# A change to a kernel

A Trainium2 kernel in raw Bass. Each change is traced through the code before it is run; then its result is given, and at the end why.

## The inputs

The reference program's inputs, by name, type and shape:

~~~text
x: float32 [4, 512, 512]
ctx_512: float32 [4, 512, 128]
L0_xattn_W_k: float32 [128, 128]
L0_xattn_b_k: float32 [128]
L0_xattn_ln_gamma: float32 [512]
L0_xattn_ln_beta: float32 [512]
L0_ffn_Wg: float32 [8, 512]
L0_ffn_W1: float32 [8, 352, 512]
L0_ffn_W2: float32 [8, 352, 512]
L0_ffn_W3: float32 [8, 512, 352]
~~~

## The kernel

This version passes the check below. Parts that the changes do not touch are left out, as marked.

~~~python
from contextlib import ExitStack
import numpy as np
import concourse.bass as bass
from concourse import mybir
ALU = mybir.AluOpType
ACT = mybir.ActivationFunctionType
F32, F16, BF16, I32, U32 = mybir.dt.float32, mybir.dt.float16, mybir.dt.bfloat16, mybir.dt.int32, mybir.dt.uint32
AX = mybir.AxisListType
P = 128
B, N, D = 4, 512, 512
C = 128
E, H = 8, 352
T = B * N
TPB = N // P
G = T // P
DC = D // P
HCH = [(0, 128), (128, 128), (256, 96)]
HC = len(HCH)
TOPK = 2
NT = (TOPK * T + E * (P - 1)) // P
# ... lines 21 to 23 left out
NTHR = T // P
W12N, W3N = DC * 2 * H, HC * D
WH = W12N // 2
EARLY = 2
# ... lines 28 to 38 stand in the diff
WSCALE = 2.0 ** 15
def wait(eng, sem, value):
    if isinstance(value, int) and value <= 0:
        return
    eng.wait_ge(sem, value)
def build(nc, x, xT, ctxT, wkT, bk, gamma, beta, wgT, w12, w3, out):
    ctx = ExitStack()
    with ctx:
        def sb(name, shape, dt=F32):
            return ctx.enter_context(nc.sbuf_tensor(name, shape, dt))
        def sem(name):
            return ctx.enter_context(nc.semaphore(name))
# ... lines 51 to 54 left out
        wst = [Wp[:, (e + 1) * 2 * W12N:(e + 2) * 2 * W12N].bitcast(F32) for e in range(E)]
        stage = sb("stage", [P, DC * N + T])
        w3p = [stage[:, o:o + W3N].bitcast(F16) for o in (0, DC * N)]
        xT_s = stage[:, 0:DC * N]
        ctx_s = stage[:, DC * N:DC * N + T]
        wjunk = Wp[:, 0:WH].bitcast(BF16)
        x_s = [W3[:, g * D:(g + 1) * D] if g < G - TPB else stage[:, DC * N + (g - G + TPB) * D:DC * N + (g - G + TPB + 1) * D]
               for g in range(G)]
        wk_s = sb("wk_s", [P, C])
        bk_s = sb("bk_s", [P, 1])
        wg_s = sb("wg_s", [P, DC, E])
        gam_s = sb("gam_s", [P, N])
        beta_s = sb("beta_s", [P, N])
        ng_s = sb("ng_s", [P, 3, ROW])
        kv_s = sb("kv_s", [P, N])
        kvg_s = sb("kvg_s", [P, N])
        kvj_s = sb("kvj_s", [P, TPB, C])
        G_s = sb("G_s", [P, C])
        oT_s = sb("oT_s", [P, N])
        prod_s = sb("prod_s", [P, N])
        L_s = sb("L_s", [P, 2, N])
# ... lines 76 to 82 left out
        ones16 = sb("ones16", [P, P], F16)
        iota = sb("iota", [P, P])
        thr = sb("thr", [P, NTHR])
        tok1 = sb("tok1", [P, G])
# ... lines 87 to 91 left out
        spare_v = sb("spare_v", [1, 16])
# ... lines 93 to 119 left out
        einv = sb("einv", [P, 2])
        xsum = sb("xsum", [P, 2])
        xneg = sb("xneg", [P, 2])
        ssq = sb("ssq", [P, 2])
# ... lines 124 to 130 stand in the diff
        edl = sb("edl", [P, G])
        wden = sb("wden", [P, G])
        wrow = sb("wrow", [P, G, 4])
        oh = sb("oh", [P, G, TOPK, E], F16)
# ... lines 135 to 139 left out
        pick = sb("pick", [P, TPB * TOPK, E])
# ... lines 141 to 146 left out
        csum = sb("csum", [P, B, E], F16)
# ... lines 148 to 150 left out
        posi = sb("posi", [P, G * TOPK], I32)
        qi = sb("qi", [P, G * TOPK], I32)
        ri = sb("ri", [P, G * TOPK], I32)
        qf = sb("qf", [P, G * TOPK], F16)
        rf = sb("rf", [P, G * TOPK], F16)
        steps8 = sb("steps8", [P, P, TPB * TOPK], F16)
        tok16 = sb("tok16", [P, G, TOPK], F16)
# ... lines 158 to 162 left out
        COLS = TPB * TOPK
        oh_r = xT_s[:, 0:P * COLS].bitcast(F16).rearrange("p (a r c) -> p a r c", r=P, c=COLS)
        oh_c = xT_s[:, P * COLS:2 * P * COLS].bitcast(F16).rearrange("p (a r c) -> p a r c", r=P, c=COLS)
        cmp_t = beta_s[:, 0:NQ * E].rearrange("p (t e) -> p t e", e=E)
# ... lines 167 to 172 left out
        hT = [n_s[:, k, 0:HC * P].bitcast(F16).rearrange("p (k c m) -> p k (c m)", k=2, m=P) for k in range(2)]
        ym = [oT_s[:, :], kvj_s[:, :, :].rearrange("p a n -> p (a n)")]
        wm = sb("wm", [P, 2])
        wsel = sb("wsel", [P, 2])
# ... lines 177 to 183 stand in the diff
        s_xT = sem("s_xT")
        s_xl = [sem(f"s_xl{g}") for g in range(G)]
        s_w = [sem(f"s_wl{i}") for i in range(E)]
        s_w3 = [sem(f"s_w3_{i}") for i in range(E)]
        s_wq, s_wqp, s_wsum, s_wmax, s_wrs, s_wsc, s_wrec, s_winv = [
            sem(n) for n in ("s_wq", "s_wqp", "s_wsum", "s_wmax", "s_wrs", "s_wsc", "s_wrec", "s_winv")]
        s_hi, s_lo, s_raw = sem("s_hi"), sem("s_lo"), sem("s_raw")
        s_w3q, s_w3qp, s_w3s, s_w3r, s_w3sc, s_w3rec, s_yinv, s_yt = [
            sem(n) for n in ("s_w3q", "s_w3qp", "s_w3s", "s_w3r", "s_w3sc", "s_w3rec", "s_yinv", "s_yt")]
        s_w3h, s_w3l = sem("s_w3h"), sem("s_w3l")
        s_stn = [sem(f"s_stn{i}") for i in range(4)]
        s_wst = sem("s_wst")
        s_zr = sem("s_zr")
        s_ngam = sem("s_ngam")
        s_kvp, s_kv, s_kneg, s_kvc, s_kvjp, s_kvj = [sem(n) for n in ("s_kvp", "s_kv", "s_kneg", "s_kvc", "s_kvjp", "s_kvj")]
        s_Gp, s_G, s_op, s_o, s_ogp, s_prod, s_mp, s_msq, s_kvg = [
            sem(n) for n in ("s_Gp", "s_G", "s_op", "s_o", "s_ogp", "s_prod", "s_mp", "s_msq", "s_kvg")]
# ... lines 201 to 208 stand in the diff
                             "s_sel", "s_tabT", "s_gp", "s_et", "s_eoff", "s_esp", "s_jcol")]
        s_idx = sem("s_idx")
        s_ng = [sem(f"s_ng{i}") for i in range(3)]
        s_mTp, s_mT, s_ml, s_ap, s_a, s_bp, s_h, s_hTp, s_hT, s_hl, s_yp, s_y, s_ws, s_wm = [
            sem(n) for n in ("s_mTp", "s_mT", "s_ml", "s_ap", "s_a", "s_bp", "s_h", "s_hTp", "s_hT", "s_hl", "s_yp", "s_y", "s_ws", "s_wm")]
        s_sct = sem("s_sct")
        NCONST = 21
        def hold(eng, site, *waits):
            for s, v in waits:
                wait(eng, s, v)
            if all(isinstance(v, int) for _, v in waits):
                return
            if eng is nc.vector or eng.engine == nc.vector.engine:
                eng.memset(spare_v[:, site:site + 1], 0.0)
            else:
                eng.tensor_tensor(spare_p[0:1, site:site + 1], half[0:1, :], half[0:1, :], ALU.add)
        def real(b):
            return 0 <= b < B
# ... lines 227 to 231 left out
        def score_bank(g):
            return bank[2 + g % 3] if g > G - TPB else bank[7]
        def ring_free(eng, q):
            eng.wait_ge(s_eoff, 3)
            eng.wait_ge(s_op, B)
# ... lines 237 to 241 left out
        def _(eng):
# ... lines 243 to 245 left out
            def load_x(g):
                eng.dma_start(x_s[g], xrows[g]).then_inc(s_xl[g], 16)
            def load_xT(b):
                eng.wait_ge(s_op, b)
# ... lines 250 to 268 stand in the diff
            def slot(s):
                g = s + XAHEAD
                if TPB < g < G:
# ... lines 272 to 277 stand in the diff
                if row(s - 1):
                    g = s - 1
                    eng.wait_ge(s_x1, g + 1)
                    eng.dma_start(orows[bass.ds(g, 1)].rearrange("a p d -> (a p) d"), x_s[g]).then_inc(s_xl[g], 16)
                    eng.wait_ge(s_n, g + 1)
                    eng.dma_start(nrows[bass.ds(g, 1), :, 0:D].rearrange("a p d -> (a p) d"), n_t[g % 4]).then_inc(s_stn[g % 4], 16)
            def router_store(part):
                g0, g1 = PART[part], PART[part + 1]
                eng.wait_ge(s_w2, part + 1)
                eng.wait_ge(s_wi, g1 // TPB)
                eng.dma_start(nrows[bass.ds(g0, g1 - g0), :, D:ROW].rearrange("g p k -> p g k"),
                              wrow[:, bass.ds(g0, g1 - g0), :]).then_inc(s_wst, 16)
# ... lines 290 to 297 left out
        def _(eng):
            eng.memset(ones16[:, :], 1.0).then_inc(s_const, 1)
# ... lines 300 to 312 left out
            for dst, step, n, first, mul in ((iota, 1, P, 0, 0), (thr, P, NTHR, 0, 0), (tok1, P, G, 1, 1), (dump1, 0, 1, T + 1, 1),
                                             (ecode, NTHR, E, 0, 0), (epart, 0, E, 0, 1)):
                eng.iota(dst[:, :], [[step, n]], base=first, channel_multiplier=mul,
# ... lines 316 to 324 left out
            def scale(g):
# ... lines 326 to 329 left out
            def norm(g):
                k = g % 2
                eng.wait_ge(s_sq, g + 1)
                eng.tensor_tensor(vd[:, k:k + 1], ssq[:, k:k + 1], inv_d[:, :], ALU.mult).then_inc(s_vd, 1)
                eng.wait_ge(s_vd, g + 1)
                eng.tensor_tensor(vr[:, k:k + 1], vd[:, k:k + 1], eps_x[:, :], ALU.add).then_inc(s_vr, 1)
                eng.wait_ge(s_vr, g + 1)
                wait(eng, s_n, g - 1)
                eng.tensor_tensor(rstd[:, k:k + 1], vr[:, k:k + 1], half[:, :], ALU.pow).then_inc(s_rs, 1)
                hold(eng, 0, (s_rs, g + 1), (s_stn[g % 4], 16 * (g // 4)), (s_nTp, g - 3))
# ... lines 340 to 346 stand in the diff
                cols = bass.ds(b * TPB, TPB)
                eng.wait_ge(s_ti, TPB * (b + 1) + 1)
                pair = slice(b % 2 * TPB, (b % 2 + 1) * TPB)
                eng.tensor_tensor(dlt[:, cols], top[:, pair, 1], top[:, pair, 0], ALU.subtract).then_inc(s_dl, 1)
            def router_weights(part):
                g0, g1 = PART[part], PART[part + 1]
                cols = slice(g0, g1)
                eng.wait_ge(s_ed, part + 1)
                eng.tensor_tensor(wden[:, cols], edl[:, cols], ones[:, 0:g1 - g0], ALU.add).then_inc(s_wd, 1)
                eng.wait_ge(s_wd, part + 1)
                w1 = wrow[:, cols, 0:1].rearrange("p g a -> p (g a)")
                w2 = wrow[:, cols, 1:2].rearrange("p g a -> p (g a)")
                eng.tensor_tensor(w1, wden[:, cols], mone[:, 0:1].to_broadcast([P, g1 - g0]), ALU.pow).then_inc(s_w1, 1)
                eng.wait_ge(s_w1, part + 1)
                eng.tensor_tensor(w2, edl[:, cols], w1, ALU.mult).then_inc(s_w2, 1)
            def first_low():
                eng.wait_ge(s_hi, 1)
                eng.tensor_scalar(wst[0][:, 0:WH], wst[0][:, 0:WH], wscale[:, 0:1], None, ALU.mult).then_inc(s_raw, 1)
                eng.wait_ge(s_raw, 1)
                eng.tensor_tensor(Wp[:, W12N:W12N + WH], wst[0][:, 0:WH], Wp[:, 0:WH], ALU.subtract).then_inc(s_lo, 1)
            def weight_root():
                eng.wait_ge(s_wmax, 1)
                eng.tensor_tensor(wrs[:, :], wsum[:, :], half[:, 0:1].to_broadcast([P, E]), ALU.pow).then_inc(s_wrs, 1)
            def slot(s):
                b = batch_at(s, 3, -2)
                if b is not None:
                    router_gap(b)
                if row(s + 1):
                    scale(s + 1)
                b = batch_at(s, 0, 1)
                if b is not None:
# ... lines 378 to 380 left out
                if s == 13:
                    eng.wait_ge(s_mp, B)
# ... lines 383 to 393 left out
            eng.wait_ge(s_idx, 1)
# ... lines 395 to 409 left out
            eng.tensor_tensor(w3rs[:, :], w3sum[:, :], half[:, 0:1].to_broadcast([P, E]), ALU.pow).then_inc(s_w3r, 1)
            for g in range(G):
                eng.wait_ge(s_xl[g], 32)
            eng.wait_ge(s_idx, 2)
# ... lines 414 to 420 left out
        def _(eng):
            eng.wait_ge(s_const, 5)
            eng.activation(spare_a[:, 0:1], half[:, :], ACT.Exp)
            def kv_evac(b):
# ... lines 425 to 427 left out
                eng.activation(kv_s[:, :], bank[0][:, :], ACT.Identity, bias=bk_s[:, 0:1], accum_out=ksum[:, 0:1]).then_inc(s_kv, 1)
            def kvj_evac(b):
# ... lines 430 to 432 left out
                eng.activation(kvj_s[:, :, :].rearrange("p a n -> p (a n)"), bank[1][:, :], ACT.Copy).then_inc(s_kvj, 1)
            def o_evac(b):
# ... lines 435 to 437 left out
                eng.activation(oT_s[:, :], bank[1][:, :], ACT.Copy).then_inc(s_o, 1)
            def scaled(g):
# ... lines 440 to 443 left out
                eng.activation(L_s[:, k, :], bank[2 + g % 3][:, :], ACT.Copy, scale=alpha[:, k:k + 1]).then_inc(s_T, 1)
            def turned(g):
                eng.wait_ge(s_nTp, g + 1)
                eng.wait_ge(s_scp, g + 1)
                eng.activation(nT_s[:, g % 2, :], bank[6][:, :], ACT.Copy).then_inc(s_nT, 1)
            def weigh(g):
# ... lines 450 to 452 left out
                eng.activation(L_s[:, k, :], L_s[:, k, :], ACT.Exp, scale=-1.0, bias=lmin[:, k:k + 1],
                               accum_out=esum[:, k:k + 1]).then_inc(s_E, 1)
            def spread(g):
                k = g % 2
                eng.wait_ge(s_xn, g + 1)
                wait(eng, s_vd, g - 1)
                wait(eng, s_sq, g)
                eng.activation(junk[:, :], x_s[g], ACT.Square, bias=xneg[:, k:k + 1],
                               accum_out=ssq[:, k:k + 1]).then_inc(s_sq, 1)
            def slot(s):
# ... lines 463 to 470 left out
                if b is not None:
                    kv_evac(b)
                b = batch_at(s, 3, 2)
                if b is not None:
                    kvj_evac(b)
                if row(s - 1):
                    spread(s - 1)
                if row(s + 1):
                    weigh(s + 1)
# ... lines 480 to 489 stand in the diff
                wait(eng, s_w3q, k)
                if k == 0:
                    eng.wait_ge(s_wq, 2 * E)
# ... lines 493 to 498 stand in the diff
                eng.activation(edl[:, g0:g1], dlt[:, g0:g1], ACT.Exp).then_inc(s_ed, 1)
            def squares(k, h):
                eng.wait_ge(s_w[k], 16)
                wait(eng, s_wq, 2 * k + h)
                eng.activation(wjunk, wst[k][:, h * WH:(h + 1) * WH], ACT.Square,
                               accum_out=wsq[:, k, h:h + 1]).then_inc(s_wq, 1)
            def w12_high(k, h):
                if k >= E:
                    return
                eng.wait_ge(s_wsc, 1)
                if k == 0:
                    eng.wait_ge(s_w3q, 2)
                wait(eng, s_lo, 2 * k - 1)
# ... lines 512 to 537 stand in the diff
            eng.activation(spare_a[:, 1:2], half[:, :], ACT.Silu)
            for k in range(4, E):
                w3_square(k)
            def mT_evac(t):
                if t < NT:
                    eng.wait_ge(s_mTp, t + 1)
                    wait(eng, s_bp, t - 1)
                    eng.activation(nTm[t % 2][:, 0:D], bank[5][:, :], ACT.Copy, scale=NSCALE).then_inc(s_mT, 1)
            def w3_high(t, e, c):
                if t < NT:
                    wait(eng, s_yp, t - 1)
                    eng.activation(w3p[t % 2][:, c * D:(c + 1) * D], W3[:, bass.ds(e * W3N + c * D, D)], ACT.Copy,
                                   scale=w3sc[:, bass.ds(e, 1)]).then_inc(s_w3h, 1)
            def tile(t):
                r, e = t % 2, None
                if t < NT:
# ... lines 554 to 556 left out
                    eng.activation(act_a[r], bank[r][:, 0:H], ACT.Silu, scale=winv[:, bass.ds(e, 1)]).then_inc(s_a, 1)
                if t > 0:
                    eng.wait_ge(s_hTp, t)
                    wait(eng, s_yp, t - 2)
                    eng.activation(hT[1 - r][:, 0, :], bank[6][:, 0:HC * P], ACT.Copy).then_inc(s_hT, 1)
# ... lines 562 to 564 left out
                w12_high(t + EARLY, 0)
# ... lines 566 to 569 left out
                w12_high(t + EARLY, 1)
                if t > 0:
# ... lines 572 to 574 left out
                    eng.activation(ym[1 - r], ybank(t - 1)[:, :], ACT.Copy, scale=wm[:, 1 - r:2 - r]).then_inc(s_y, 1)
            eng.wait_ge(s_et, 1)
            eng.wait_ge(s_tab, B)
# ... lines 578 to 581 left out
            w12_high(1, 0)
            w12_high(1, 1)
# ... lines 584 to 587 left out
        def _(eng):
            def centre_keys(b):
                eng.wait_ge(s_kv, b + 1)
                eng.tensor_scalar(kneg[:, :], ksum[:, :], -1.0 / N, None, ALU.mult).then_inc(s_kneg, 1)
                eng.wait_ge(s_kneg, b + 1)
                eng.tensor_scalar(kv_s[:, :], kv_s[:, :], kneg[:, 0:1], None, ALU.add).then_inc(s_kvc, 1)
            def gram_copy(b):
                eng.wait_ge(s_Gp, b + 1)
                wait(eng, s_ogp, b)
                eng.tensor_scalar(G_s[:, :], bank[0][:, 0:C], 1.0 / N, None, ALU.mult).then_inc(s_G, 1)
            def square_in(b):
# ... lines 599 to 601 left out
                eng.tensor_tensor(prod_s[:, :], bank[0][:, :], oT_s[:, :], ALU.mult).then_inc(s_prod, 1)
            def mean_square(b):
                eng.wait_ge(s_mp, b + 1)
                eng.tensor_scalar(msq[:, :], bank[1][:, 0:TPB], N * SEPS * XEPS, None, ALU.add).then_inc(s_msq, 1)
            def x_stats(g):
# ... lines 607 to 609 left out
                hold(eng, 3, (s_bn, g + 1))
                eng.bn_aggr(mv[:, k, :], bn[:, k, :]).then_inc(s_mv, 1)
            def scale_in(g):
# ... lines 613 to 616 left out
                eng.tensor_scalar(va[:, k:k + 1], mv[:, k, 1:2], N * SEPS, msq[:, i:i + 1], ALU.mult, ALU.add).then_inc(s_va, 1)
            def classes(q):
                g0, m = q * TPB, TPB
                i0 = g0 % TPB
                eng.wait_ge(s_ti, g0 + m + 1)
                eng.tensor_copy(wrow[:, g0:g0 + m, 2:4], topi[:, i0:i0 + m, 0:2]).then_inc(s_wi, 1)
                eng.wait_ge(s_wi, q + 1)
                eng.tensor_tensor(oh[:, g0:g0 + m, :, :], wrow[:, g0:g0 + m, 2:4, None].to_broadcast([P, m, TOPK, E]),
                                  iota[:, None, None, 0:E].to_broadcast([P, m, TOPK, E]), ALU.is_equal).then_inc(s_oh, 1)
            def class_sums(q):
                g0 = q * TPB
                eng.wait_ge(s_oh, q + 1)
                with nc.allow_low_precision(reason="whole numbers up to 8"):
                    eng.tensor_reduce(csum[:, q, :], oh[:, g0:g0 + TPB, :, :].rearrange("p g k e -> p e (g k)"), AX.X, ALU.add).then_inc(s_cs, 1)
            def places(q):
                g0, m = q * TPB, TPB
                cols = slice(g0 * TOPK, (g0 + m) * TOPK)
                eng.wait_ge(s_rank, q + 1)
                wait(eng, s_pos, q)
                eng.tensor_tensor(pick[:, 0:m * TOPK, :].rearrange("p (g k) e -> p g k e", k=TOPK), oh[:, g0:g0 + m, :, :],
                                  bank[0][:, 0:m * E].rearrange("p (g e) -> p g e", e=E)[:, :, None, :].to_broadcast([P, m, TOPK, E]),
                                  ALU.mult).then_inc(s_pick, 1)
                eng.wait_ge(s_pick, q + 1)
                with nc.allow_low_precision(reason="whole numbers up to 16384"):
                    eng.tensor_reduce(posi[:, cols], pick[:, 0:m * TOPK, :], AX.X, ALU.add).then_inc(s_pos, 1)
                eng.wait_ge(s_pos, q + 1)
                eng.tensor_scalar(ri[:, cols], posi[:, cols], P - 1, None, ALU.bitwise_and).then_inc(s_rq, 1)
                eng.tensor_scalar(qi[:, cols], posi[:, cols], 7, None, ALU.arith_shift_right).then_inc(s_rq, 1)
                eng.wait_ge(s_rq, 2 * q + 1)
                eng.tensor_copy(rf[:, cols], ri[:, cols]).then_inc(s_rqf, 1)
                eng.wait_ge(s_rq, 2 * q + 2)
                eng.tensor_copy(qf[:, cols], qi[:, cols]).then_inc(s_rqf, 1)
            def columns(q):
                g0, m = q * TPB, TPB
                i0, a = g0 % TPB * TOPK, g0 // TPB % 2
                ring_free(eng, q)
                cols, ring = slice(g0 * TOPK, (g0 + m) * TOPK), slice(i0, i0 + m * TOPK)
                shape = [P, P, m * TOPK]
                eng.wait_ge(s_rqf, 2 * q + 1)
# ... lines 656 to 664 stand in the diff
                eng.wait_ge(s_wsum, 1)
                eng.tensor_tensor(wsum[:, :], wsum[:, :], guard[:, :], ALU.max).then_inc(s_wmax, 1)
            def weight_scale():
                eng.wait_ge(s_wrs, 1)
                eng.tensor_scalar(wscale[:, :], wrs[:, :], WSCALE, None, ALU.mult).then_inc(s_wsc, 1)
                eng.tensor_scalar(winvh[:, :], wrs[:, :], 2.0 ** 7 / (WSCALE * NSCALE), None, ALU.mult).then_inc(s_winv, 1)
                eng.reciprocal(wrec[:, :], wrs[:, :]).then_inc(s_wrec, 1)
                eng.wait_ge(s_wrec, 1)
                eng.tensor_scalar(winv[:, :], wrec[:, :], 1.0 / (WSCALE * NSCALE), None, ALU.mult).then_inc(s_winv, 1)
            def w12_low(k, h):
# ... lines 675 to 678 left out
                cols = slice(h * WH, (h + 1) * WH)
                high = Wp[:, 2 * k * W12N:(2 * k + 1) * W12N]
                low = Wp[:, (2 * k + 1) * W12N:(2 * k + 2) * W12N]
                eng.scalar_tensor_tensor(low[:, cols], wst[k][:, cols], wscale[:, k:k + 1], high[:, cols],
                                         ALU.mult, ALU.subtract).then_inc(s_lo, 1)
            def least(g):
                k = g % 2
                hold(eng, 4, (s_T, g + 1), (s_E, g - 1))
                eng.tensor_tensor_reduce(L_s[:, k, :], L_s[:, k, :], beta_s[:, :], 1.0, 3.0e38, ALU.add, ALU.min,
                                         lmin[:, k:k + 1]).then_inc(s_L, 1)
            def residual(g):
# ... lines 690 to 693 left out
                wait(eng, s_sq, g - 1)
                wait(eng, s_n, g - 1)
                eng.scalar_tensor_tensor(x_s[g], L_s[:, k, :], einv[:, k:k + 1], x_s[g], ALU.mult, ALU.add,
                                         accum_out=xsum[:, k:k + 1]).then_inc(s_x1, 1)
                eng.wait_ge(s_x1, g + 1)
                eng.tensor_scalar(xneg[:, k:k + 1], xsum[:, k:k + 1], -1.0 / D, None, ALU.mult).then_inc(s_xn, 1)
# ... lines 700 to 712 stand in the diff
                b = batch_at(s, 3, 1)
                if b is not None:
                    square_in(b)
                if row(s - 2):
# ... lines 717 to 754 stand in the diff
            eng.tensor_copy(tok16[:, :, :], tok1[:, :, None].to_broadcast([P, G, TOPK])).then_inc(s_eoff, 1)
            eng.tensor_copy(eoff[:, :, :], ecode[:, None, :].to_broadcast([P, TPB, E])).then_inc(s_eoff, 1)
            eng.tensor_tensor(espread[:, :], epart[:, :], ecode[:, :], ALU.subtract).then_inc(s_esp, 1)
# ... lines 758 to 773 stand in the diff
            steps = [0]
            def then(ins):
                steps[0] += 1
                ins.then_inc(s_r, 1)
                eng.wait_ge(s_r, steps[0])
            places(B - 1)
            columns(B - 1)
            eng.wait_ge(s_cntp, 1)
            then(eng.tensor_tensor(cmp_n[:, :, :], bank[1][:, 0:E, None].to_broadcast([P, E, NTHR]),
                                   thr[:, None, :].to_broadcast([P, E, NTHR]), ALU.is_gt))
# ... lines 784 to 788 left out
            then(eng.tensor_tensor_reduce(espread[:, :], start[:, :], emask[:, :], 1.0, 0.0, ALU.mult, ALU.add, qstart[:, :]))
            eng.tensor_scalar(sel[:, :], iota[:, 0:NQ], jcol[:, 0:1], qstart[:, 0:1], ALU.subtract, ALU.is_equal).then_inc(s_sel, 1)
            eng.wait_ge(s_tab, B)
            eng.tensor_copy(tabT[:, :], bank[5][:, 0:P]).then_inc(s_tabT, 1)
            eng.wait_ge(s_gp, 1)
            eng.tensor_scalar(gidx[:, :], bank[6][:, 0:NQ], -1.0, 0.0, ALU.add, ALU.max).then_inc(s_idx, 1)
            then(eng.tensor_scalar(tfree[:, 0:NQ], bank[6][:, 0:NQ], 0.0, dump1[:, 0:1], ALU.is_equal, ALU.mult))
            eng.scalar_tensor_tensor(sidx[:, :], bank[6][:, 0:NQ], -1.0, tfree[:, 0:NQ], ALU.add, ALU.add).then_inc(s_idx, 1)
            then(eng.tensor_tensor(cmp_t, iota[:, 0:NQ, None].to_broadcast([P, NQ, E]),
                                   tend[:, None, :].to_broadcast([P, NQ, E]), ALU.is_ge))
# ... lines 799 to 804 left out
            def w3_scale():
                eng.wait_ge(s_w3r, 1)
                eng.tensor_scalar(w3sc[:, :], w3rs[:, :], WSCALE, None, ALU.mult).then_inc(s_w3sc, 1)
                eng.reciprocal(w3rec[:, :], w3rs[:, :]).then_inc(s_w3rec, 1)
                eng.wait_ge(s_winv, 2)
                eng.scalar_tensor_tensor(yinv[:, :], winv[:, :], 2.0 ** 28, winv[:, :], ALU.mult, ALU.mult).then_inc(s_yt, 1)
                eng.wait_ge(s_yt, 1)
                eng.wait_ge(s_w3rec, 1)
                eng.tensor_tensor(yinv[:, :], yinv[:, :], w3rec[:, :], ALU.mult).then_inc(s_yinv, 1)
            def w3_low(t, e, c):
                r = t % 2
                eng.wait_ge(s_w3h, HC * t + c + 1)
                eng.scalar_tensor_tensor(w3p[r][:, W3N + c * D:W3N + (c + 1) * D], W3[:, bass.ds(e * W3N + c * D, D)],
                                         w3sc[:, bass.ds(e, 1)], w3p[r][:, c * D:(c + 1) * D], ALU.mult, ALU.subtract).then_inc(s_w3l, 1)
            def low_rows(t):
                if t < NT:
                    eng.wait_ge(s_mT, t + 1)
                    eng.scalar_tensor_tensor(nTm[t % 2][:, D:2 * D], bank[5][:, :], NSCALE, nTm[t % 2][:, 0:D], ALU.mult,
                                             ALU.subtract).then_inc(s_ml, 1)
            def tile(t):
                r = t % 2
                if t < NT:
# ... lines 827 to 829 left out
                    eng.tensor_scalar(wsel[:, :], ng[t % 3][:, D + 2:D + 4], ecol[:, t:t + 1], yinv[:, bass.ds(e, 1)],
                                      ALU.is_equal, ALU.mult).then_inc(s_ws, 1)
                    eng.wait_ge(s_ws, t + 1)
                    wait(eng, s_y, t - 1)
                    eng.tensor_tensor_reduce(wmul[:, :], wsel[:, :], ng[t % 3][:, D:D + 2], 1.0, 0.0, ALU.mult, ALU.add,
# ... lines 835 to 838 left out
                if t < NT:
# ... lines 840 to 845 left out
                    eng.scalar_tensor_tensor(hid[r], bank[2 + r][:, 0:H], winvh[:, bass.ds(e, 1)], act_a[r], ALU.mult, ALU.mult).then_inc(s_h, 1)
# ... lines 847 to 859 left out
            w12_low(1, 1)
            eng.wait_ge(s_yinv, 1)
            for t in range(NT + 1):
                tile(t)
# ... lines 864 to 869 stand in the diff
                               skip_group_check=True)
            def rank(q):
                g0, m = q * TPB, TPB
                eng.wait_ge(s_eoff, 3)
                eng.wait_ge(s_oh, q + 1)
                wait(eng, s_cs, q)
                eng.wait_ge(s_prod, B)
                wait(eng, s_pick, q)
                eng.matmul(bank[0][:, 0:m * E], ones16[:, :], eoff[:, 0:m, :].rearrange("p a e -> p (a e)"), start=True, stop=False)
                for a in range(m):
                    for earlier in range(q):
                        eng.matmul(bank[0][:, a * E:(a + 1) * E], ones16[:, :], csum[:, earlier, :], start=False, stop=False,
                                   skip_group_check=True)
                    for k in range(TOPK):
                        if a > 0:
                            eng.matmul(bank[0][:, a * E:m * E], ones16[:, :], oh[:, g0:g0 + m - a, k, :], start=False, stop=False,
                                       skip_group_check=True)
                for k in range(TOPK):
                    mm = eng.matmul(bank[0][:, 0:m * E], below[:, :], oh[:, g0:g0 + m, k, :], start=False, stop=(k == TOPK - 1))
                mm.then_inc(s_rank, 1)
            def counts():
                eng.wait_ge(s_wsum, 1)
                eng.wait_ge(s_cs, B)
                for q in range(B):
                    mm = eng.matmul(bank[1][:, 0:E], ones16[:, :], csum[:, q, :], start=(q == 0), stop=(q == B - 1))
                mm.then_inc(s_cntp, 1)
            def table(q):
# ... lines 897 to 903 stand in the diff
                tabled.append(q)
                mm.then_inc(s_tab, 1)
            def keys(b):
                wait(eng, s_prod, b)
                eng.matmul(bank[0][:, :], wk_s[:, :], ctx_s[:, bass.ds(b * N, N)], start=True, stop=True).then_inc(s_kvp, 1)
# ... lines 909 to 920 left out
            def outs(b):
                eng.wait_ge(s_xT, 16 * (b + 1))
                eng.wait_ge(s_kvj, b + 1)
                for c in range(DC):
                    mm = eng.matmul(bank[1][:, :], kvj_s[:, c, :], xT_s[:, c * N:(c + 1) * N], start=(c == 0), stop=(c == DC - 1))
# ... lines 926 to 941 left out
            def turn_n(g):
                eng.wait_ge(s_n, g + 1)
                wait(eng, s_nT, g)
                for c in range(DC):
                    mm = eng.transpose(bank[6][:, c * P:(c + 1) * P], n_t[g % 4][:, c * P:(c + 1) * P], ident[:, :])
                mm.then_inc(s_nTp, 1)
            def weight_norms():
                eng.wait_ge(s_msq, B)
                eng.wait_ge(s_wq, 2 * E)
                eng.matmul(bank[1][:, 0:2 * E], ones[:, :], wsq[:, :, :].rearrange("p e h -> p (e h)"), start=True, stop=True).then_inc(s_wqp, 1)
# ... lines 952 to 958 stand in the diff
                    mm = eng.matmul(score_bank(g)[:, 0:E], nT_s[:, g % 2, c * P:(c + 1) * P], wg_s[:, c, :], start=(c == 0), stop=(c == DC - 1))
                mm.then_inc(s_scp, 1)
            def slot(s):
                b = batch_at(s, 1, 1)
# ... lines 963 to 965 left out
                if b is not None:
                    turn_keys(b)
                b = batch_at(s, 2, 2)
                if b is not None:
# ... lines 970 to 972 left out
                    if b == 2:
                        eng.wait_ge(s_cin, 16 * 2)
                    keys(b)
                if row(s - 5):
# ... lines 977 to 985 stand in the diff
                b = batch_at(s, 1, 1)
                if b is not None:
                    gram_outs(b)
                if row(s + 3):
                    sims(s + 3)
                b = batch_at(s, 0, 1)
                if b is not None:
                    outs(b)
                if row(s - 3):
                    turn_n(s - 3)
                if s == 13:
                    weight_norms()
# ... lines 998 to 1004 stand in the diff
            warm(ones16[:, :], WARM_SLOT)
            gram(0)
            outs(0)
# ... lines 1008 to 1030 stand in the diff
            eng.matmul(bank[6][:, 0:NQ], tabT[:, :], sel[:, :], start=True, stop=True).then_inc(s_gp, 1)
            warm(oh[:, :, :, :].rearrange("p g k e -> p (g k e)"), WARM_GATHER, 7)
            def turn_rows(t):
                if t < NT:
# ... lines 1035 to 1047 left out
            def tile(t):
# ... lines 1049 to 1067 left out
                if t > 0:
# ... lines 1069 to 1072 left out
                    for c, (h0, n) in enumerate(HCH):
                        h_high, h_low = [hT[1 - r][0:n, k, c * P:(c + 1) * P] for k in range(2)]
                        w_high, w_low = [w3p[1 - r][0:n, k * W3N + c * D:k * W3N + (c + 1) * D] for k in range(2)]
                        for k, (h_, w_) in enumerate(((h_high, w_high), (h_low, w_high), (h_high, w_low))):
                            mm = eng.matmul(ybank(t - 1)[:, :], h_, w_, start=(c == 0 and k == 0),
# ... lines 1078 to 1084 stand in the diff
            turn_rows(0)
            for t in range(NT + 1):
                tile(t)
def kernel(x, ctx_512, L0_xattn_W_k, L0_xattn_b_k, L0_xattn_ln_gamma, L0_xattn_ln_beta, L0_ffn_Wg, L0_ffn_W1, L0_ffn_W2, L0_ffn_W3):
    import concourse.bacc as bacc
    from concourse.bass_utils import run_bass_kernel_spmd
    def chunks(a):
        return np.ascontiguousarray(a.reshape(-1, P, a.shape[-1]).transpose(1, 0, 2))
    x = np.asarray(x)
    w1, w2, w3 = np.asarray(L0_ffn_W1), np.asarray(L0_ffn_W2), np.asarray(L0_ffn_W3)
    w12 = np.stack([w1.transpose(0, 2, 1), w2.transpose(0, 2, 1)], axis=2)
    w3t = w3.transpose(0, 2, 1)
    arrays = {
        "x": np.ascontiguousarray(x.reshape(T, D)),
        "xT": np.stack([chunks(x[b].T).reshape(P, DC * N) for b in range(B)]),
        "ctxT": np.ascontiguousarray(np.asarray(ctx_512).reshape(T, C).T),
        "wkT": np.ascontiguousarray(np.asarray(L0_xattn_W_k).T),
        "bk": np.asarray(L0_xattn_b_k).reshape(P, 1),
        "gamma": np.asarray(L0_xattn_ln_gamma).reshape(1, N),
        "beta": np.asarray(L0_xattn_ln_beta).reshape(1, N),
        "wgT": chunks(np.asarray(L0_ffn_Wg).T),
        "w12": np.stack([chunks(w12[e].reshape(D, 2 * H)).reshape(P, DC * 2 * H) for e in range(E)]),
# ... lines 1107 to 1109 left out
    aps = [nc.dram_tensor(f"in_{k}", v.shape, F32, kind="ExternalInput").ap() for k, v in arrays.items()]
# ... lines 1111 to 1113 left out
    return r.results[0]["out_0"][:T].reshape(B, N, D)
~~~

## The check

Each version is built for the chip and then run in the instruction-level simulator with its race detector on. The run must end, and the outputs must be finite and agree with the reference within bounds. A version can fail by a data race, a semaphore race, a deadlock, NaN or inf, wrong values, a read of memory that it has not written, or a refusal by the build. The simulator fills memory that was never written with NaN and refuses most reads of bytes that still belong to an earlier tile. The race detector takes semaphore waits and drains, with what follows from them, as order. Queue order serves between TensorE's matmuls and transposes, except in the row-tile case below; on another engine it does not order a compute instruction's write after an earlier compute instruction's read, whatever the distance. It also counts as data races, when nothing orders them, two engines on one PSUM bank and 32-partition quadrant, reads included; two matmuls from different row tiles of one tiling mode into one bank and quadrant; and two Pool instructions in which different Q7 cores both read or both write the same 16 partitions, the cores being counted from each operand's start partition. A wait on an engine's compute instruction covers its earlier compute instructions. Most reads of SBUF or PSUM bytes last written under another tensor's name are refused, padding included.

## Change 1, to the kernel above

~~~diff
--- before.py
+++ after.py
@@ -28,11 +28,11 @@
 XAHEAD = 8
 FIRST = -3
 W3_ORDER = (4, 5, 6, 7, 0, 1, 2, 3)
-W3_LOAD_SLOT = (9, 10, 11, 12, 13, 14, 15, 16)
+W3_LOAD_SLOT = (11, 12, 13, 14, 14, 15, 15, 16)
 WARM_GATHER = 20
-WARM_DRAIN = 16
+WARM_DRAIN = 6
 WARM_SLOT = 8
-WARM_LATE = 20
+WARM_LATE = 12
 WARM_START = 30
 PART = (0, G - TPB, G)
 NSCALE = 2.0 ** 10
@@ -124,7 +124,6 @@
         vd = sb("vd", [P, 2])
         vr = sb("vr", [P, 2])
         rstd = sb("rstd", [P, 2])
-        sc = sb("sc", [P, E])
         top = sb("top", [P, 2 * TPB, 8])
         topi = sb("topi", [P, TPB, 8], U32)
         dlt = sb("dlt", [P, G])
@@ -177,7 +176,9 @@
         wmul = sb("wmul", [P, 2])
         s_const = sem("s_const")
         s_key = sem("s_key")
+        s_bk = sem("s_bk")
         s_gam = sem("s_gam")
+        s_beta = sem("s_beta")
         s_cin = sem("s_cin")
         s_ctx1 = sem("s_ctx1")
         s_zst = sem("s_zst")
@@ -201,8 +202,8 @@
         s_dl, s_ed, s_wd, s_w1, s_w2, s_wi = [sem(n) for n in ("s_dl", "s_ed", "s_wd", "s_w1", "s_w2", "s_wi")]
         s_bn, s_mv, s_va, s_al, s_S, s_T, s_L, s_E, s_ei, s_x1 = [
             sem(n) for n in ("s_bn", "s_mv", "s_va", "s_al", "s_S", "s_T", "s_L", "s_E", "s_ei", "s_x1")]
-        s_xn, s_sq, s_vd, s_vr, s_rs, s_n, s_nTp, s_nT, s_scp, s_sc, s_top, s_ti = [
-            sem(n) for n in ("s_xn", "s_sq", "s_vd", "s_vr", "s_rs", "s_n", "s_nTp", "s_nT", "s_scp", "s_sc", "s_top", "s_ti")]
+        s_xn, s_sq, s_vd, s_vr, s_rs, s_n, s_nTp, s_nT, s_scp, s_top, s_ti = [
+            sem(n) for n in ("s_xn", "s_sq", "s_vd", "s_vr", "s_rs", "s_n", "s_nTp", "s_nT", "s_scp", "s_top", "s_ti")]
         s_r = sem("s_r")
         s_oh, s_cs, s_rank, s_cntp, s_pick, s_pos, s_rq, s_rqf, s_ohp, s_ohr, s_ohc, s_tab, s_sel, s_tabT, s_gp, s_et, s_eoff, s_esp, s_jcol = [
             sem(n) for n in ("s_oh", "s_cs", "s_rank", "s_cntp", "s_pick", "s_pos", "s_rq", "s_rqf", "s_ohp", "s_ohr", "s_ohc", "s_tab",
@@ -250,19 +251,20 @@
                 eng.dma_start(xT_s, xT[bass.ds(b, 1)].rearrange("a p n -> p (a n)")).then_inc(s_xT, 16)
             def load_w12(e):
                 eng.dma_start(wst[e], w12[e]).then_inc(s_w[e], 16)
-            for dst, src in ((wk_s[:, :], wkT), (ctx_s[:, 0:N], ctxT[:, 0:N]), (bk_s[:, :], bk)):
+            eng.dma_start(bk_s[:, :], bk).then_inc(s_bk, 16)
+            for dst, src in ((wk_s[:, :], wkT), (ctx_s[:, 0:N], ctxT[:, 0:N])):
                 eng.dma_start(dst, src).then_inc(s_key, 16)
             eng.dma_start(xT_s, xT[0]).then_inc(s_xT, 16)
             eng.dma_start(gam_s[:, :], gamma.to_broadcast([P, N])).then_inc(s_gam, 16)
             load_x(0)
             load_w12(0)
-            eng.dma_start(beta_s[:, :], beta.to_broadcast([P, N])).then_inc(s_gam, 16)
+            eng.dma_start(beta_s[:, :], beta.to_broadcast([P, N])).then_inc(s_beta, 16)
             load_x(1)
             eng.dma_start(ctx_s[:, N:2 * N], ctxT[:, N:2 * N]).then_inc(s_ctx1, 16)
             load_x(2)
             eng.dma_start(wg_s[:, :, :], wgT).then_inc(s_cin, 16)
+            load_x(3)
             load_w12(1)
-            load_x(3)
             load_xT(1)
             load_x(4)
             eng.dma_start(ctx_s[:, 2 * N:T], ctxT[:, 2 * N:T]).then_inc(s_cin, 16)
@@ -272,6 +274,8 @@
                     if g >= G - TPB:
                         eng.wait_ge(s_kvp, g - (G - TPB) + 1)
                     load_x(g)
+                if s % 2 == 0 and 2 <= s // 2 + 3 < E:
+                    load_w12(s // 2 + 3)
                 b = batch_at(s, 0, 2)
                 if b is not None:
                     load_xT(b)
@@ -340,7 +344,7 @@
                 eng.tensor_scalar(n_t[g % 4], x_s[g], xneg[:, k:k + 1], rstd[:, k:k + 1], ALU.add, ALU.mult).then_inc(s_n, 1)
             def gamma_keys(b):
                 eng.wait_ge(s_kvc, b + 1)
-                wait(eng, s_ngam, 2)
+                wait(eng, s_ngam, 1)
                 wait(eng, s_S, TPB * b)
                 eng.tensor_tensor(kvg_s[:, :], kv_s[:, :], gam_s[:, :], ALU.mult).then_inc(s_kvg, 1)
             def router_gap(b):
@@ -480,10 +484,10 @@
                 b = batch_at(s, 0, 1)
                 if b is not None:
                     o_evac(b)
-                if s in (13, 14):
-                    w3_square(s - 13)
-                if s in (15, 16):
-                    w12_high(0, s - 15)
+                if s in (14, 15):
+                    w3_square(s - 14)
+                if s == 16:
+                    w12_high(0, 0)
             def w3_square(k):
                 e = W3_ORDER[k]
                 eng.wait_ge(s_w3[e], 16)
@@ -493,6 +497,12 @@
                 if k > 1:
                     eng.wait_ge(s_x1, G)
                 eng.activation(w3junk[k > 1], W3[:, e * W3N:(e + 1) * W3N], ACT.Square, accum_out=w3sq[:, e:e + 1]).then_inc(s_w3q, 1)
+            def number(q):
+                eng.wait_ge(s_ohp, q + 1)
+                for i in range(TPB):
+                    cols = slice(i * TOPK, (i + 1) * TOPK)
+                    eng.activation(oh_r[:, q % 2, :, cols], oh_r[:, q % 2, :, cols], ACT.Copy,
+                                   scale=tok1[:, q * TPB + i:q * TPB + i + 1]).then_inc(s_ohr, 1)
             def router_exp(part):
                 g0, g1 = PART[part], PART[part + 1]
                 eng.wait_ge(s_dl, g1 // TPB)
@@ -512,26 +522,26 @@
                 eng.activation(Wp[:, 2 * k * W12N + h * WH:2 * k * W12N + (h + 1) * WH], wst[k][:, h * WH:(h + 1) * WH],
                                ACT.Copy, scale=wscale[:, k:k + 1]).then_inc(s_hi, 1)
             def weight_loads(n):
-                if n % 2 == 0 and 2 <= (n + 6) // 2 < E:
-                    e = (n + 6) // 2
-                    eng.dma_start(wst[e], w12[e]).then_inc(s_w[e], 16)
-                if n in W3_LOAD_SLOT:
-                    e = W3_ORDER[W3_LOAD_SLOT.index(n)]
+                for e in [e for e, at in zip(W3_ORDER, W3_LOAD_SLOT) if at == n]:
                     if e < TPB:
                         for g in range(e * W3N // D, (e + 1) * W3N // D):
                             eng.wait_ge(s_xl[g], 32)
                         eng.wait_ge(s_n, (e + 1) * W3N // D)
                     eng.dma_start(W3[:, e * W3N:(e + 1) * W3N], w3[e]).then_inc(s_w3[e], 16)
-            eng.wait_ge(s_key, 16 * 3)
+            eng.wait_ge(s_bk, 16)
             kv_evac(0)
             kvj_evac(0)
             o_evac(0)
             for s in range(FIRST, G + 1):
                 slot(s)
             turned(G - 3)
+            number(0)
             turned(G - 2)
             router_exp(0)
             turned(G - 1)
+            number(1)
+            w12_high(0, 1)
+            number(2)
             w3_square(2)
             w3_square(3)
             router_exp(1)
@@ -656,9 +666,10 @@
                 eng.tensor_tensor(oh_r[:, a, :, ring], steps8[:, :, ring], rf[:, None, cols].to_broadcast(shape), ALU.is_equal).then_inc(s_ohp, 1)
                 eng.wait_ge(s_rqf, 2 * q + 2)
                 eng.tensor_tensor(oh_c[:, a, :, ring], steps8[:, :, ring], qf[:, None, cols].to_broadcast(shape), ALU.is_equal).then_inc(s_ohc, 1)
-                eng.wait_ge(s_ohp, q + 1)
-                eng.tensor_tensor(oh_r[:, a, :, ring], oh_r[:, a, :, ring],
-                                  tok16[:, g0:g0 + m, :].rearrange("p g k -> p (g k)")[:, None, :].to_broadcast(shape), ALU.mult).then_inc(s_ohr, 1)
+                if q == B - 1:
+                    eng.wait_ge(s_ohp, q + 1)
+                    eng.tensor_tensor(oh_r[:, a, :, ring], oh_r[:, a, :, ring],
+                                      tok16[:, g0:g0 + m, :].rearrange("p g k -> p (g k)")[:, None, :].to_broadcast(shape), ALU.mult).then_inc(s_ohr, 1)
             def weight_sums():
                 eng.wait_ge(s_wqp, 1)
                 eng.tensor_reduce(wsum[:, :], bank[1][:, 0:2 * E].rearrange("p (e h) -> p e h", h=2), AX.X, ALU.add).then_inc(s_wsum, 1)
@@ -700,13 +711,10 @@
             def chosen(g):
                 b, i = g // TPB, g % TPB
                 eng.wait_ge(s_scp, g + 3)
-                eng.wait_ge(s_ti, g + 1)
-                eng.tensor_copy(sc[:, :], score_bank(g)[:, 0:E]).then_inc(s_sc, 1)
-                hold(eng, 5, (s_sc, g + 2))
                 wait(eng, s_dl, b - 1)
-                eng.max(top[:, g % (2 * TPB), :], sc[:, :]).then_inc(s_top, 1)
-                hold(eng, 6, (s_top, g + 1))
-                eng.max_index(topi[:, i, :], top[:, g % (2 * TPB), :], sc[:, :]).then_inc(s_ti, 1)
+                eng.max(top[:, g % (2 * TPB), :], score_bank(g)[:, 0:E]).then_inc(s_top, 1)
+                eng.wait_ge(s_top, g + 1)
+                eng.max_index(topi[:, i, :], top[:, g % (2 * TPB), :], score_bank(g)[:, 0:E]).then_inc(s_ti, 1)
             def slot(s):
                 if row(s):
                     scale_in(s)
@@ -717,38 +725,32 @@
                     residual(s - 2)
                 if row(s + 2):
                     x_stats(s + 2)
-                if s == 13:
-                    places(0)
-                if s == 14:
-                    columns(0)
-                if s == 15:
-                    places(1)
-                if s == 16:
-                    columns(1)
                 b = batch_at(s, 0, 1)
                 if b is not None:
                     centre_keys(b)
                 b = batch_at(s, 2, 1)
-                if b is not None:
+                if b:
                     gram_copy(b)
                 if row(s - 6):
                     chosen(s - 6)
                 if s == 14:
                     weight_sums()
-                if s == 15:
-                    weight_scale()
                 b = batch_at(s, 1, -2)
                 if b is not None:
                     classes(b)
                     class_sums(b)
                 if row(s):
                     least(s)
+                if s == 15:
+                    places(0)
+                if s == 16:
+                    weight_scale()
+                    columns(0)
                 b = batch_at(s, 3, 1)
                 if b is not None:
                     mean_square(b)
             eng.memset(spare_v[:, 12:13], 0.0).then_inc(s_scp, 1)
             eng.memset(spare_v[:, 13:14], 0.0).then_inc(s_scp, 1)
-            eng.memset(spare_v[:, 14:15], 0.0).then_inc(s_sc, 1)
             eng.memset(spare_v[:, 15:16], 0.0).then_inc(s_ti, 1)
             eng.wait_ge(s_const, NCONST)
             eng.tensor_copy(steps8[:, :, :], iota[:, :, None].to_broadcast([P, P, TPB * TOPK])).then_inc(s_eoff, 1)
@@ -758,16 +760,20 @@
             eng.wait_ge(s_esp, 1)
             eng.tensor_tensor_reduce(espread[:, :], espread[:, :], emask[:, :], 1.0, 0.0, ALU.mult, ALU.add, jcol[:, :]).then_inc(s_jcol, 1)
             centre_keys(0)
-            eng.wait_ge(s_gam, 16 * 2)
+            eng.wait_ge(s_gam, 16)
             eng.tensor_scalar(gam_s[:, :], gam_s[:, :], -1.0, None, ALU.mult).then_inc(s_ngam, 1)
+            gram_copy(0)
+            eng.wait_ge(s_beta, 16)
             eng.tensor_scalar(beta_s[:, :], beta_s[:, :], -1.0, None, ALU.mult).then_inc(s_ngam, 1)
             for s in range(FIRST + 1, G + 2):
                 slot(s)
+            places(1)
             chosen(G - 4)
+            columns(1)
+            chosen(G - 3)
             places(2)
-            chosen(G - 3)
+            chosen(G - 2)
             columns(2)
-            chosen(G - 2)
             chosen(G - 1)
             classes(3)
             class_sums(3)
@@ -864,6 +870,7 @@
         @block.tensor
         def _(eng):
             tabled = []
+            wide = steps8[:, :, :].rearrange("p a c -> p (a c)")[:, 0:3 * P]
             def warm(moving, times, home=5):
                 for _ in range(times):
                     eng.matmul(bank[home][:, P:P + moving.shape[-1]], ones16[:, :], moving, start=home != 5 or not tabled, stop=True,
@@ -897,7 +904,7 @@
                 g0, m = q * TPB, TPB
                 i0, a = g0 % TPB * TOPK, g0 // TPB % 2
                 eng.wait_ge(s_ohc, q + 1)
-                eng.wait_ge(s_ohr, q + 1)
+                eng.wait_ge(s_ohr, min(TPB * (q + 1), TPB * (B - 1) + 1))
                 for c in range(m * TOPK):
                     mm = eng.matmul(bank[5][:, 0:P], oh_c[:, a, :, i0 + c], oh_r[:, a, :, i0 + c], start=(q == 0 and c == 0),
                                     stop=(q == B - 1 and c == m * TOPK - 1), skip_group_check=True)
@@ -952,7 +959,7 @@
             def router(g):
                 eng.wait_ge(s_nT, g + 1)
                 if score_bank(g) is bank[7]:
-                    eng.wait_ge(s_sc, g + 1)
+                    eng.wait_ge(s_ti, g + 1)
                 else:
                     eng.wait_ge(s_T, G)
                 for c in range(DC):
@@ -977,9 +984,12 @@
                     if s == 5:
                         eng.wait_ge(s_cin, 16 * 2)
                     router(s - 5)
-                warm(ones16[:, :], WARM_SLOT if s < 11 else WARM_LATE)
-                if s in (12, 14):
-                    rank((s - 12) // 2)
+                if s < 11:
+                    warm(ones16[:, :], WARM_SLOT)
+                else:
+                    warm(wide, WARM_LATE)
+                if s == 12:
+                    rank(0)
                 b = batch_at(s, 2, 1)
                 if b:
                     squares(b)
@@ -998,7 +1008,7 @@
             eng.wait_ge(s_const, 1)
             warm(ones16[:, :], WARM_START)
             eng.wait_ge(s_const, NCONST)
-            eng.wait_ge(s_key, 16 * 3)
+            eng.wait_ge(s_key, 16 * 2)
             keys(0)
             warm(ones16[:, :], 2 * WARM_SLOT)
             turn_keys(0)
@@ -1008,23 +1018,23 @@
             for s in range(FIRST, G):
                 slot(s)
             router(G - 5)
-            warm(ones16[:, :], WARM_DRAIN)
+            rank(1)
+            warm(wide, WARM_DRAIN)
             turn_n(G - 3)
+            router(G - 4)
+            warm(wide, WARM_DRAIN)
+            turn_n(G - 2)
+            router(G - 3)
+            rank(2)
+            turn_n(G - 1)
+            router(G - 2)
             table(0)
-            router(G - 4)
-            turn_n(G - 2)
-            rank(2)
-            router(G - 3)
-            warm(ones16[:, :], WARM_DRAIN)
-            turn_n(G - 1)
+            router(G - 1)
             table(1)
-            router(G - 2)
-            warm(ones16[:, :], WARM_DRAIN)
-            router(G - 1)
-            warm(ones16[:, :], WARM_DRAIN)
             rank(3)
             counts()
             table(2)
+            warm(wide, WARM_DRAIN)
             table(3)
             eng.wait_ge(s_sel, 1)
             eng.wait_ge(s_tabT, 1)
@@ -1078,7 +1088,7 @@
                                             stop=(c == HC - 1 and k == 2))
                     mm.then_inc(s_yp, 1)
             eng.wait_ge(s_w3q, E)
-            eng.wait_ge(s_sc, G + 1)
+            eng.wait_ge(s_ti, G + 1)
             eng.matmul(bank[4][:, 0:E], ones[:, :], w3sq[:, :], start=True, stop=True).then_inc(s_w3qp, 1)
             eng.wait_ge(s_et, 1)
             eng.wait_ge(s_idx, 2)
~~~

### Trace

Step 1. Hunks in order.
- Constants: W3_LOAD_SLOT later, WARM counts changed.
- Tile `sc` and semaphore `s_sc` are removed. `s_bk` and `s_beta` are added.
- Sync: bk moves to `s_bk`, beta to `s_beta`, `load_x(3)` and `load_w12(1)` swap, and `load_w12(s // 2 + 3)` joins the sync slot.
- Pool: `gamma_keys` waits `s_ngam` 1.
- ACT: `w3_square` moves to slots 14 and 15, `w12_high(0,0)` to slot 16, `w12_high(0,1)` to the tail. New `number(q)` scales `oh_r` in place and increments `s_ohr`. The w12 loads leave `weight_loads`.
- Vector: `columns` multiplies only for q == 3. `chosen` reads the score bank directly. `places`, `columns`, `weight_scale` and `gram_copy(0)` move.
- PE: `wide` warm-ups into bank 5, a new `s_ohr` threshold in `table`, `s_ti` in place of `s_sc`, `rank` and `table` reordered.

Step 2. Constant loads. `s_key` now receives two DMAs and PE waits `16 * 2`, so both have fully landed. ACT waits `s_bk` 16 before its bias use. `s_gam` and `s_beta` carry one DMA each, waited at 16. Closed.

Step 3. Does `least` read beta before its negation finishes? The path through `s_ngam` 2 is gone, because Pool stops at 1. The negation still precedes slot -2 on Vector, where `x_stats(0)` runs `hold(eng, 3, (s_bn, g + 1))`. That wait is on a later Vector instruction and so covers the negation. `least(0)` comes at slot 0. The gamma negation carries the first `s_ngam` increment, so Pool's wait is sound as well.

Step 4. `gram_copy(0)` in the prologue waits `s_Gp` 1. PE issues `gram(0)` before its loop, after `turn_keys(0)`, and `centre_keys(0)` precedes the copy on Vector. The slot condition becomes `if b:`, which skips b = 0, so the copy happens once. `batch_at` is left out; its uses fit b = 0 at s = -2.

Step 5. w12 loads. For even s from -2 to 8, e runs 2 to 7, each with its own `s_w[e]`. The load of e = 7 follows the store of row 6, which needs `s_n` 7 and so ACT `spread(6)` at slot 7. The slots of ACT `squares` are left out; nothing printed puts `squares(7)` ahead of that. For W3, e = 3 at slot 16 still waits `s_xl[9..11]` at 32 and `s_n` 12. The zip places each of the eight experts exactly once.

Step 6. `chosen` on PSUM. `max` takes one PSUM input of eight fp32. `max_index` takes `top` from SBUF and the scores from PSUM, and the PSUM page exempts the match-load pair from its one-PSUM-input limit. `router(g)` on bank 7 waits `s_ti` g + 1; with the memset's one count, that is `max_index` of row g - 1 completed. `router(0)` waits 1, the memset's. For g = 13, 14, 15 the banks are 3, 4, 2 behind `s_T` G, and the late bank 4 matmul waits `s_ti` 17, meaning all sixteen rows. `top` feeds `max_index` after `wait_ge(s_top, g + 1)`. No bank conflict results.

Step 7. `wide` is [128, 384] f16, written to bank 5 columns 128 to 511, which is exactly the bank's end. `steps8` is written in Vector's prologue before `centre_keys(0)`, and PE has waited on later Vector work long before s = 11. After `table(0)`, `start` is False, so the table's accumulation bits survive in columns 0 to 127.

Step 8. Does the tail deadlock? PE: `router(11)`, `rank(1)`, `turn_n(13)`, `router(12)`, `turn_n(14)`, `router(13)`, `rank(2)`, `turn_n(15)`, `router(14)`, `table(0)`, `router(15)`, `table(1)`, `rank(3)`. ACT: `turned(13)`, `number(0)`, `turned(14)`, `router_exp(0)`, `turned(15)`, `number(1)`, `w12_high(0,1)`, `number(2)`. `number(0)` needs `columns(0)`, Vector slot 16. `rank(1)` needs `places(0)`, slot 15. `number(1)` needs `columns(1)`, which follows `chosen(12)` and so `router(12)`. `columns(2)` needs `table(0)`, if the omitted part of `ring_free` guards ring reuse, and `table(0)` needs `number(0)`. No cycle appears. The place of Pool's `first_low` call is left out.

Step 9. Values in `number`. For q = 1, i = 2 the columns are 4:6 and the scale is `tok1[:, 6:7]`, which matches `tok16[:, 6, :]`. Tokens reach 2048, exact in f16. `tok1` was complete before Vector built the rings, and `s_ohp` carries that to ACT. The values agree.

Step 10. Who increments `s_ohr`, and when? ACT adds four per q for q = 0, 1, 2, giving 12. Vector adds one in `columns(3)`, giving 13. `table` waits `min(TPB * (q + 1), TPB * (B - 1) + 1)`: 4, 8, 12, 13. The question is whether Vector's one can arrive before ACT's twelfth.
For 4 and 8: `columns(3)` follows `places(3)`, which waits `s_rank` 4. `rank(3)` stands after `table(1)` on PE, so both waits have passed before Vector's increment.
For 12: Vector's path to `columns(3)` is `columns(2)`, `chosen(15)`, `classes(3)`, `class_sums(3)`, `places(3)`. `chosen(15)` needs `router(15)`, hence `turned(15)`, which ACT issues before `number(1)`. `rank(3)` follows `table(1)`, hence `number(1)`. None of these waits on `number(2)`, which stands behind `w12_high(0,1)`. The ring slots differ too: `number(2)` uses `oh_r[:, 0]` and `columns(3)` uses `oh_r[:, 1]`.
So at `table(2)` the count 12 can be 11 from ACT plus 1 from Vector. `table(2)` could then read `oh_r[:, 0]` columns 6:8 before the last `activation` writes them.

Step 11. Could something unseen order them? `ring_free` has omitted lines, but its visible ones wait only `s_eoff` and `s_op`, and reuse of ring 1 concerns `table(1)`. Vector's own `eng.wait_ge(s_ohp, q + 1)` concerns its own write. No printed line makes Vector wait on ACT's last `s_ohr` increment.

Step 12. Forecast. The operands, banks, token values and tail order close. The fault is the two-engine semaphore: the `s_ohr` ≥ 12 wait of `table(2)` can be met by different sets of increments, whatever the actual timing. The stale read of `oh_r` follows from the same hole, so the semaphore race is expected as the first report, ahead of a data race.

Verdict before the run: it fails with a semaphore race (chance of passing: 10 in 100).

### Result

The version failed with a semaphore race.

~~~text
SemaphoreRace: DVE (I-3857) increments semaphore 221:s_ohr from 12 to 13 and is not ordered after PE (I-6801)'s wait for it >= 12, which can be met by Activation (I-1220) (incremented it to 9), Activation (I-1221) (incremented it to 10), Activation (I-1222) (incremented it to 11), Activation (I-1223) (incremented it to 12) and also by Activation (I-1220) (incremented it to 9), Activation (I-1221) (incremented it to 10), Activation (I-1222) (incremented it to 11) and this update: on hardware the wait may pass after either.
~~~

## Trying a fix

Step 10 found this. I-6801 is `table(2)` on PE waiting for 12. I-1220 to I-1223 are the four activations of ACT's `number(2)`, counts 9 to 12. I-3857 is Vector's multiply in `columns(3)`, which must leave `s_ohr`; Vector's own `s_ohc` can carry it to `table(3)`.

~~~diff
--- before.py
+++ after.py
@@ -670,5 +670,5 @@
                     eng.wait_ge(s_ohp, q + 1)
                     eng.tensor_tensor(oh_r[:, a, :, ring], oh_r[:, a, :, ring],
-                                      tok16[:, g0:g0 + m, :].rearrange("p g k -> p (g k)")[:, None, :].to_broadcast(shape), ALU.mult).then_inc(s_ohr, 1)
+                                      tok16[:, g0:g0 + m, :].rearrange("p g k -> p (g k)")[:, None, :].to_broadcast(shape), ALU.mult).then_inc(s_ohc, 1)
             def weight_sums():
                 eng.wait_ge(s_wqp, 1)
@@ -904,6 +904,6 @@
                 g0, m = q * TPB, TPB
                 i0, a = g0 % TPB * TOPK, g0 // TPB % 2
-                eng.wait_ge(s_ohc, q + 1)
-                eng.wait_ge(s_ohr, min(TPB * (q + 1), TPB * (B - 1) + 1))
+                eng.wait_ge(s_ohc, q + 1 + (q == B - 1))
+                eng.wait_ge(s_ohr, min(TPB * (q + 1), TPB * (B - 1)))
                 for c in range(m * TOPK):
                     mm = eng.matmul(bank[5][:, 0:P], oh_c[:, a, :, i0 + c], oh_r[:, a, :, i0 + c], start=(q == 0 and c == 0),
~~~

`s_ohr` then rises only on ACT, to 12, and `s_ohc` only on Vector, to 5. `table(3)` waits 5, so both rings of `columns(3)` are complete. No wait is added on Vector or ACT, no semaphore and no space, so no new cycle arises. The risk is an unseen use of either semaphore in a left-out line, or a second fault in the reordered tail that the first report hid. Chance of passing: 80 in 100.

The patched version passed the check.

The pass confirms that single-engine counts close the race and the check found no second fault behind the first report; the patched version was not run on a chip. The patch cures the fault and adds no wait on ACT or Vector, so `number(2)` may still overlap Vector's tail. "must leave `s_ohr`" is too strong: in `columns(3)`, a wait for `s_ohr` 12 before the multiply would order its increment after the counted ones, at the price of holding the multiply until `number(2)` has ended.

## Why change 1 failed

For a wait for at least a count, where every increment is 1 as here, an increment on another engine that the wait did not count is safe only when it is ordered after the wait or after the increments that the wait counted. Before the change every `s_ohr` increment came from Vector, one for each `columns` call, so a later one could not stand in for an earlier one.

By the code a chip can be harmed: engines run independently, and with Vector's increment early, `table(2)` could pass after eleven ACT increments and read columns 6:8 of `oh_r[:, 0]` before the last `activation` has multiplied them, giving wrong token numbers. How often is not run.

The trace in hindsight. The forecast was right. Step 10 decided it: its "11 from ACT plus 1 from Vector" is the second of the two sets that the message prints.

Step 5 leaned on the unprinted `squares` slots, step 4 on `batch_at`, and steps 8 and 11 on the omitted part of `ring_free`. The message settles step 11's doubt: nothing unseen ordered Vector's increment after PE's wait or after ACT's last counted increment. The pass of the patched version supports the closings of steps 2 to 9, since the patch changes only the semaphore that Vector's multiply increments and the two waits of `table`.

To carry over. When a change moves some increments of a semaphore to a second engine, check for each threshold whether the other engine's increment can arrive before the last one that the wait needs; a correct total does not show which increments make it up.
